# A change to a kernel

A Trainium2 kernel in raw Bass. Each change is traced through the code before it is run; then its result is given, and at the end why.

## The inputs

From the reference program:

~~~python
kernel_name = 'mk_seq_preln_d1_jaxref_r4_335a24'
~~~

The reference program's inputs, by name, type and shape:

~~~text
L0_attn_x: float32 [8, 1024, 256]
L0_attn_ln_g: float32 [256]
L0_attn_ln_b: float32 [256]
L0_attn_W_in: float32 [1024, 256]
L0_attn_conv_w: float32 [512, 4]
L0_attn_conv_b: float32 [512]
L0_attn_W_xp: float32 [48, 512]
L0_attn_W_dt: float32 [512, 16]
L0_attn_b_dt: float32 [512]
L0_attn_A_log: float32 [512, 16]
L0_attn_D: float32 [512]
L0_attn_W_out: float32 [256, 512]
L0_ffn_router_w: float32 [256, 8]
L0_ffn_router_b: float32 [8]
L0_ffn_we_gate: float32 [8, 256, 256]
L0_ffn_we_up: float32 [8, 256, 256]
L0_ffn_we_down: float32 [8, 256, 256]
~~~

## The kernel

This version passes the check below. Parts that the changes do not touch are left out, as marked.

~~~python
from contextlib import ExitStack
import numpy as np
import concourse.bass as bass
from concourse import mybir
F32 = mybir.dt.float32
U32 = mybir.dt.uint32
ALU = mybir.AluOpType
ACT = mybir.ActivationFunctionType
P = 128
BATCH, SEQ, DM = 8, 1024, 256
DI, NS, TAPS, RANK = 512, 16, 4, 16
NE = 8
T = 512
NQ = BATCH * SEQ // T
NT = T // P
DC = DM // P
CC = DI // P
R = 4
G = NS // R
J = P // 32
UN = CC * G
EPS = 1e-5
FT_X, FT_U, FT_Z, FT_XD, FT_DT = 0, DC, DC + CC, DC + 2 * CC, DC + 2 * CC + 1
FT = FT_DT + CC
TP_O, TP_A, TP_B, TP_E = 0, 1, 2, 3
EXPERT_PIECES = []
for _e in range(NE):
    EXPERT_PIECES += [("gu", _e, 0), ("gu", _e, 1)]
    if _e:
        EXPERT_PIECES.append(("down", _e - 1, 0))
EXPERT_PIECES.append(("down", NE - 1, 0))
TP = TP_E + len(EXPERT_PIECES)
RELEASE = []
for _k in range(TP):
    _who = "act" if _k == TP_A or (_k >= TP_E and EXPERT_PIECES[_k - TP_E][0] == "down") else "dve"
    RELEASE.append((_who, sum(r[0] == _who for r in RELEASE) + 1))
REL_N = {w: sum(r[0] == w for r in RELEASE) for w in ("act", "dve")}
DOWN_AT = {p[1]: TP_E + k for k, p in enumerate(EXPERT_PIECES) if p[0] == "down"}
def mamba_moe(nc, x, w_in, w_xp, w_dt, w_out, w_moe, chan, a_log, ln_gb, r_w, r_b, consts, out):
    with ExitStack() as ctx:
        def sb(name, shape, dt=F32):
            return ctx.enter_context(nc.sbuf_tensor(name, shape, dt))
        def sem(name):
            return ctx.enter_context(nc.semaphore(name))
# ... lines 45 to 59 left out
        w_e = sb("w_e", [P, 2, DC * 2 * DM + 2 * DM])
# ... lines 61 to 70 left out
        sz = sb("sz", [P, 2, CC, T])
# ... lines 72 to 84 left out
        x2 = sb("x2", [P, NT, DM])
# ... lines 86 to 95 left out
        fr = ctx.enter_context(nc.psum_tensor("fr", [P, 2, 512], F32))
        mo = ctx.enter_context(nc.psum_tensor("mo", [P, 2, 2, 512], F32))
        yps = ctx.enter_context(nc.psum_tensor("yps", [P, 2, 512], F32))
        bc_d = nc.dram_tensor("bc_d", (2 * NS, T), F32, kind="Internal").ap()
        dt_d = nc.dram_tensor("dt_d", (2, 2, CC, P, T), F32, kind="Internal").ap()
# ... lines 101 to 112 left out
        s_fr = sem("s_fr")
        s_fra = sem("s_fra")
        s_frd = sem("s_frd")
        s_xnT = sem("s_xnT")
        s_u = sem("s_u")
        s_tap = sem("s_tap")
        s_conv = sem("s_conv")
        s_uc = sem("s_uc")
        s_sz = sem("s_sz")
        s_xd = sem("s_xd")
        s_bcw = sem("s_bcw")
        s_abs = sem("s_abs")
        s_e = sem("s_e")
        s_l = sem("s_l")
        s_m = sem("s_m")
# ... lines 128 to 141 left out
        s_mo = sem("s_mo")
# ... lines 143 to 145 left out
        s_mv2 = sem("s_mv2")
# ... lines 147 to 153 left out
        s_wts = sem("s_wts")
        s_th = sem("s_th")
        s_ga = sem("s_ga")
        s_h = sem("s_h")
        s_sc = sem("s_sc")
        s_acc = sem("s_acc")
        s_we = [sem(f"s_we{i}") for i in range(2)]
        s_out = sem("s_out")
        LG = 9
        x_v = x.rearrange("b (h i p) d -> (b h) p i d", h=SEQ // T, p=P)
        out_v = out.rearrange("b (h i p) d -> (b h) p i d", h=SEQ // T, p=P)
        def chunk(v, q):
            return v[q] if isinstance(q, int) else v[bass.ds(q, 1)].rearrange("a p i d -> p (a i) d")
        def wait(eng, s, value):
            if isinstance(value, int) and value <= 0:
                return
            eng.wait_ge(s, value)
        def counts(eng, *values):
            return [v if isinstance(v, int) else eng.snap(eng.to_reg(v), min_val=0, max_val=1 << 15) for v in values]
        def steps(eng, step):
            step(0, 0, True, False)
            step(1, 1, True, True)
            with eng.Fori(0, (NQ - 4) // 2) as i:
                step(i * 2 + 2, 0, True, True)
                step(i * 2 + 3, 1, True, True)
            step(NQ - 2, 0, True, True)
            step(NQ - 1, 1, False, True)
            step(NQ, 0, None, True)
        def pieces(n):
            lo, hi = max(0, 2 * (n - 3)), min(len(EXPERT_PIECES), 2 * (n - 2))
            return range(lo, hi) if n >= 3 else range(0)
        block = ctx.enter_context(nc.Block())
        @block.sync
        def _(sp):
            for dst, src in ((w_in_s, w_in), (w_xp_s, w_xp), (w_dt_s, w_dt), (w_out_s, w_out), (chan_s, chan),
                             (a_s, a_log), (ln_s, ln_gb), (rw_s, r_w), (rb_s, r_b), (const_s, consts)):
                sp.dma_start(dst[:], src).then_inc(s_w, 16)
            def number(q):
                return q if isinstance(q, int) else sp.snap(q, min_val=0, max_val=NQ - 1)
            def load_x(q):
                at = number(q)
                wait(sp, s_xs, q)
                sp.dma_start(xin[:], chunk(x_v, at)).then_inc(s_x, 16)
            def store_bc(q):
                wait(sp, s_xd, q + 1)
                sp.dma_start(bc_d, xd[RANK:RANK + 2 * NS, :]).then_inc(s_bcw, 16)
            def load_bc(q, g):
                stored, used = counts(sp, 16 * q + 16, UN * q - G + g + 1)
                wait(sp, s_bcw, stored)
                wait(sp, s_dbu, used)
                wait(sp, s_hc, used)
                for dst, row in ((b_bc, 0), (c_bc, NS)):
                    for r in range(R):
                        src = bc_d[row + R * g + r:row + R * g + r + 1, :].to_broadcast([32, T])
                        sp.dma_start(dst[32 * r:32 * r + 32, g, :], src).then_inc(s_bc[g], 16)
            def store_dt(q, pq, c):
                wait(sp, s_dt, CC * q + c + 1)
                sp.dma_start(dt_d[pq, 0, c], dtb[:, c % 2, :]).then_inc(s_dtw[c % 2], 16)
                sp.dma_start(dt_d[pq, 1, c], dtub[:, c % 2, :]).then_inc(s_dtw[c % 2], 16)
            def load_rep(q, pq, c):
                stored, used = counts(sp, 32 * (2 * q + c // 2 + 1), G * (CC * q + c - 1))
                wait(sp, s_dtw[c % 2], stored)
                wait(sp, s_exp, used)
                wait(sp, s_dbu, used)
                for k, (dst, s) in enumerate(((rep_dt, s_rdt), (rep_dtu, s_rdtu))):
                    src = dt_d[pq, k, c].rearrange("(j d) t -> d j t", j=J)
                    for r in range(R):
                        sp.dma_start(dst[32 * r:32 * r + 32, c % 2], src).then_inc(s[c % 2], 16)
            def load_expert(q, e):
                wait(sp, s_mo, TP * (q if e >= 2 else q - 1) + DOWN_AT[(e - 2) % NE] + 1)
                sp.dma_start(w_e[:, e % 2, :], w_moe[e]).then_inc(s_we[e % 2], 16)
            def step(q, pq, front, tail):
                scan = front is not None
                if scan:
                    load_rep(q, pq, 1)
                if front:
                    load_x(q + 1)
                for n in range(UN):
                    if scan and n == 4:
                        load_rep(q, pq, 2)
                    if scan and n == 8:
                        load_rep(q, pq, 3)
                    if front and n == 9:
                        store_bc(q + 1)
                    if front and n in (10, 11, 12, 13):
                        store_dt(q + 1, 1 - pq, n - 10)
                    if front and n == 13:
                        load_rep(q + 1, 1 - pq, 0)
                    if front and n >= 13:
                        load_bc(q + 1, n - 13)
                    if tail:
                        for k in pieces(n):
                            kind, e, _ = EXPERT_PIECES[k]
                            if kind == "down" and e + 2 < NE:
                                load_expert(q - 1, e + 2)
                if front:
                    load_bc(q + 1, G - 1)
                if tail:
                    at = number(q - 1)
                    wait(sp, s_acc, NE * (q - 1) + NE)
                    sp.dma_start(chunk(out_v, at), x2[:]).then_inc(s_out, 16)
                if scan:
                    load_expert(q, 0)
                    load_expert(q, 1)
            load_x(0)
            store_bc(0)
            for g in range(G):
                load_bc(0, g)
            for c in range(CC):
                store_dt(0, 0, c)
            load_rep(0, 0, 0)
            steps(sp, step)
            sp.wait_ge(s_out, 16 * NQ)
        @block.tensor
        def _(pe):
            pe.wait_ge(s_w, 160)
            pe.wait_ge(s_init, 2)
            def front_tile(q, pq, k):
                wait(pe, s_fra, FT * q + k - 1)
                j = (k - 2) % FT
                if j >= FT_DT:
                    wait(pe, s_frd, CC * (q if k >= 2 else q - 1) + j - FT_DT + 1)
                return fr[:, (FT * pq + k) % 2, :]
            def transpose_x(q, pq):
                for c in range(DC):
                    dst = front_tile(q, pq, FT_X + c)
                    wait(pe, s_xn, q + 1)
                    for i in range(NT):
                        last = pe.transpose(dst[:, i * P:(i + 1) * P], xn[:, i, c * P:(c + 1) * P], ident)
                    last.then_inc(s_fr, 1)
            def in_proj(q, pq, k, ch):
                dst = front_tile(q, pq, k)
                wait(pe, s_xnT, DC * (q + 1))
                for c in range(DC):
                    last = pe.matmul(dst, w_in_s[:, c, ch * P:(ch + 1) * P], xnT[:, c, :], start=c == 0, stop=c == DC - 1)
                last.then_inc(s_fr, 1)
            def x_proj(q, pq):
                dst = front_tile(q, pq, FT_XD)
                wait(pe, s_uc, CC * (q + 1))
                for c in range(CC):
                    last = pe.matmul(dst[0:RANK + 2 * NS, :], w_xp_s[:, c, :], uc[:, pq, c, :], start=c == 0, stop=c == CC - 1)
                last.then_inc(s_fr, 1)
            def dt_proj(q, pq, c):
                dst = front_tile(q, pq, FT_DT + c)
                wait(pe, s_xd, q + 1)
                pe.matmul(dst, w_dt_s[:, c * P:(c + 1) * P], xd[:], start=True, stop=True).then_inc(s_fr, 1)
            def unit(q, n):
                c, g = n // G, n % G
                if g == 0:
                    wait(pe, s_yg, CC * q + c - 1)
                wait(pe, s_hc, UN * q + n + 1)
                for j in range(J):
                    last = pe.matmul(yps[32 * j:32 * j + 32, c % 2, :], sumsel, dA[:, n % 2, j, :],
                                     start=g == 0, stop=g == G - 1)
                last.then_inc(s_ymm, 1)
            def tail_pair(q, pq, k):
                who, count = RELEASE[(k - 2) % TP]
                wait(pe, s_moa if who == "act" else s_mod, REL_N[who] * (q if k >= 2 else q - 1) + count)
                return mo[:, (TP * pq + k) % 2]
            def out_proj(q, pq):
                dst = tail_pair(q, pq, TP_O).rearrange("p a (b d) -> p (a b) d", d=DM)
                wait(pe, s_yg, CC * (q + 1))
                for i in range(NT):
                    for c in range(CC):
                        last = pe.matmul(dst[:, i, :], sz[:, pq, c, i * P:(i + 1) * P], w_out_s[:, c, :],
                                         start=c == 0, stop=c == CC - 1)
                last.then_inc(s_mo, 1)
            def transpose_xf(q, pq):
                dst = tail_pair(q, pq, TP_A)
                wait(pe, s_xf, q + 1)
                for c in range(DC):
                    for i in range(NT):
                        last = pe.transpose(dst[:, c, i * P:(i + 1) * P], xf[:, i, c * P:(c + 1) * P], ident)
                last.then_inc(s_mo, 1)
            def router(q, pq):
                dst = tail_pair(q, pq, TP_B)
                wait(pe, s_xfT, q + 1)
                for i in range(NT):
                    for c in range(DC):
                        last = pe.matmul(dst[:, 0, i * NE:(i + 1) * NE], xfT[:, c, i * P:(i + 1) * P], rw_s[:, c, :],
                                         start=c == 0, stop=c == DC - 1)
                last.then_inc(s_mo, 1)
            def expert(q, pq, k):
                kind, e, f = EXPERT_PIECES[k]
                dst = tail_pair(q, pq, TP_E + k)
                w = w_e[:, e % 2, :]
                if kind == "gu":
                    wait(pe, s_we[e % 2], 16 * ((NE // 2) * q + e // 2 + 1))
                    for a in range(2):
                        for c in range(DC):
                            col = c * 2 * DM + a * DM + f * P
                            last = pe.matmul(dst[:, a, :], w[:, col:col + P], xfT[:, c, :], start=c == 0, stop=c == DC - 1)
                else:
                    wait(pe, s_h, 2 * (NE * q + e + 1))
                    rows = dst.rearrange("p a (b d) -> p (a b) d", d=DM)
                    for i in range(NT):
                        for f in range(2):
                            col = 2 * DC * DM + f * DM
                            last = pe.matmul(rows[:, i, :], hT[:, e % 2, f, i * P:(i + 1) * P], w[:, col:col + DM],
                                             start=f == 0, stop=f == 1)
                last.then_inc(s_mo, 1)
            def front_slot(q, pq, n):
                if n == 3:
                    transpose_x(q, pq)
                if n in (4, 5):
                    for c in (2 * n - 8, 2 * n - 7):
                        in_proj(q, pq, FT_U + c, c)
                if n == 7:
                    for c in range(CC):
                        in_proj(q, pq, FT_Z + c, CC + c)
                if n == 8:
                    x_proj(q, pq)
                if n in (9, 10, 11, 12):
                    dt_proj(q, pq, n - 9)
            def step(q, pq, front, tail):
                scan = front is not None
                for n in range(UN):
                    if tail:
                        if n == 0:
                            out_proj(q - 1, 1 - pq)
                        if n == 1:
                            transpose_xf(q - 1, 1 - pq)
                        if n == 2:
                            router(q - 1, 1 - pq)
                        for k in pieces(n):
                            expert(q - 1, 1 - pq, k)
                    if front:
                        front_slot(q + 1, 1 - pq, n)
                    if scan and n:
                        unit(q, n - 1)
                if scan:
                    unit(q, UN - 1)
            for n in range(UN):
                front_slot(0, 0, n)
            steps(pe, step)
        @block.scalar
        def _(act):
            act.wait_ge(s_w, 160)
            act.activation(a_s[:], a_s[:], ACT.Exp).then_inc(s_a, 1)
            act.wait_ge(s_a, 1)
            act.activation(a_s[:], a_s[:], ACT.Copy, scale=-1.0).then_inc(s_a, 1)
            act.wait_ge(s_a, 2)
            def take_x(q, pq):
                for c in range(DC):
                    wait(act, s_fr, FT * q + FT_X + c + 1)
                    act.activation(xnT[:, c, :], fr[:, (FT * pq + FT_X + c) % 2, :], ACT.Identity,
                                   scale=ln_s[:, 0, c:c + 1], bias=ln_s[:, 1, c:c + 1]).then_inc(s_xnT, 1)
                    act.wait_ge(s_xnT, DC * q + c + 1)
                    act.sem_inc(s_fra, 1)
            def take_u(q, pq, c):
                wait(act, s_fr, FT * q + FT_U + c + 1)
                wait(act, s_conv, CC * q + c - 1)
                act.activation(ubuf[:, c % 2, TAPS - 1:], fr[:, (FT * pq + FT_U + c) % 2, :], ACT.Copy).then_inc(s_u, 1)
                act.wait_ge(s_u, CC * q + c + 1)
                act.sem_inc(s_fra, 1)
            def silus(q, pq):
                for c in range(CC):
                    wait(act, s_conv, CC * q + c + 1)
                    act.activation(uc[:, pq, c, :], uc[:, pq, c, :], ACT.Silu, bias=chan_s[:, c, TAPS:TAPS + 1]).then_inc(s_uc, 1)
                for c in range(CC):
                    wait(act, s_fr, FT * q + FT_Z + c + 1)
                    act.activation(sz[:, pq, c, :], fr[:, (FT * pq + FT_Z + c) % 2, :], ACT.Silu).then_inc(s_sz, 1)
                    act.wait_ge(s_sz, CC * q + c + 1)
                    act.sem_inc(s_fra, 1)
            def take_xd(q, pq):
                wait(act, s_fr, FT * q + FT_XD + 1)
                wait(act, s_bcw, 16 * q)
                n = RANK + 2 * NS
                act.activation(xd[0:n, :], fr[0:n, (FT * pq + FT_XD) % 2, :], ACT.Copy).then_inc(s_xd, 1)
                act.wait_ge(s_xd, q + 1)
                act.sem_inc(s_fra, 1)
            def softplus(q, pq, c):
                v = CC * q + c
                wait(act, s_fr, FT * q + FT_DT + c + 1)
                wait(act, s_dt, v)
                act.activation(t_e[:], fr[:, (FT * pq + FT_DT + c) % 2, :], ACT.Abs,
                               bias=chan_s[:, c, TAPS + 1:TAPS + 2]).then_inc(s_abs, 1)
                act.wait_ge(s_abs, v + 1)
                act.sem_inc(s_fra, 1)
                act.activation(t_e[:], t_e[:], ACT.Exp, scale=-1.0).then_inc(s_e, 1)
                act.wait_ge(s_e, v + 1)
                wait(act, s_dtw[c % 2], 32 * (2 * q + c // 2))
                act.activation(dtb[:, c % 2, :], t_e[:], ACT.Ln, bias=1.0).then_inc(s_l, 1)
            def unit(q, n):
                c = n // G
                if n % G == 0:
                    wait(act, s_rdt[c % 2], 64 * (2 * q + c // 2 + 1))
                wait(act, s_ymm, UN * q + n - 1)
                for j in range(J):
                    last = act.activation(dA[:, n % 2, j, :], rep_dt[:, c % 2, j, :], ACT.Exp, scale=a_s[:, n, j:j + 1])
                last.then_inc(s_exp, 1)
            def take_xf(q, pq):
                wait(act, s_mo, TP * q + TP_A + 1)
                act.activation(xfT[:], mo[:, (TP * pq + TP_A) % 2], ACT.Copy).then_inc(s_xfT, 1)
                act.wait_ge(s_xfT, q + 1)
                act.sem_inc(s_moa, 1)
            def gap_exp(q):
                wait(act, s_gap, q + 1)
                act.activation(gap[:, :, 1], gap[:, :, 0], ACT.Exp).then_inc(s_ge, 1)
            def expert(q, pq, k):
                kind, e, f = EXPERT_PIECES[k]
                wait(act, s_mo, TP * q + TP_E + k + 1)
                src = mo[:, (TP * pq + TP_E + k) % 2]
                if kind == "gu":
                    wait(act, s_h, 2 * (NE * q + e) + f - 1)
                    act.activation(th[:, f, :], src[:, 0, :], ACT.Tanh, scale=0.5).then_inc(s_th, 1)
                else:
                    wait(act, s_acc, NE * q + e)
                    if e == 0:
                        wait(act, s_wts, q + 1)
                    rows = src.rearrange("p a (b d) -> p (a b) d", d=DM)
                    for i in range(NT):
                        last = act.activation(xf[:, i, :], rows[:, i, :], ACT.Copy, scale=wts[:, 1, i, e:e + 1])
                    last.then_inc(s_sc, 1)
                    act.wait_ge(s_sc, NE * q + e + 1)
                    act.sem_inc(s_moa, 1)
            def front_slot(q, pq, n):
                if n == 3:
                    take_x(q, pq)
                if n in (4, 5):
                    for c in (2 * n - 8, 2 * n - 7):
                        take_u(q, pq, c)
                if n == 7:
                    silus(q, pq)
                if n == 8:
                    take_xd(q, pq)
                if n in (9, 10, 11, 12):
                    softplus(q, pq, n - 9)
            def step(q, pq, front, tail):
                scan = front is not None
                for n in range(UN):
                    if tail:
                        if n == 1:
                            take_xf(q - 1, 1 - pq)
                        if n == 2:
                            gap_exp(q - 1)
                        for k in pieces(n):
                            expert(q - 1, 1 - pq, k)
                    if front:
                        front_slot(q + 1, 1 - pq, n)
                    if scan:
                        unit(q, n)
            for n in range(UN):
                front_slot(0, 0, n)
            steps(act, step)
        @block.vector
        def _(dve):
            dve.wait_ge(s_w, 160)
            def moments(k, src, done, bn):
                for i in range(NT):
                    last = dve.bn_stats(stats[:, k, i, :], src[:, i, :])
                last.then_inc(s_bn, 1)
                dve.wait_ge(s_bn, bn)
                dve.sem_inc(s_agg, 1)
                for i in range(NT):
                    last = dve.bn_aggr(mv[:, k, i, :], stats[:, k, i, :])
                last.then_inc(done, 1)
            def norm_x(q, pq):
                wait(dve, s_rs, q + 1)
                wait(dve, s_fr, FT * (q - 1) + FT_X + DC)
                for i in range(NT):
                    last = dve.tensor_scalar(xn[:, i, :], xin[:, i, :], mv[:, 0, i, 0:1], rst[:, 0, i, 1:2], ALU.subtract, ALU.mult)
                last.then_inc(s_y, 1)
                dve.wait_ge(s_y, q + 1)
                dve.tensor_tensor(xs[:, pq], xin[:], xn[:], ALU.add).then_inc(s_xs, 1)
                dve.wait_ge(s_xs, q + 1)
                for i in range(NT):
                    last = dve.tensor_scalar(xn[:, i, :], xn[:, i, :], rst[:, 0, i, 3:4], None, ALU.mult)
                last.then_inc(s_xn, 1)
            def conv(q, pq, c):
                v = CC * q + c
                ub, dst = ubuf[:, c % 2, :], uc[:, pq, c, :]
                wait(dve, s_conv, v - 1)
                if pq == 0:
                    dve.memset(ub[:, 0:TAPS - 1], 0.0).then_inc(s_tap, 1)
                else:
                    dve.tensor_copy(ub[:, 0:TAPS - 1], halo[:, c, :]).then_inc(s_tap, 1)
                dve.wait_ge(s_tap, 4 * v + 1)
                wait(dve, s_u, v + 1)
                dve.tensor_scalar(dst, ub[:, 0:T], chan_s[:, c, 0:1], None, ALU.mult).then_inc(s_tap, 1)
                for k in range(1, TAPS):
                    dve.wait_ge(s_tap, 4 * v + 1 + k)
                    ins = dve.scalar_tensor_tensor(dst, ub[:, k:k + T], chan_s[:, c, k:k + 1], dst, ALU.mult, ALU.add)
                    if k < TAPS - 1:
                        ins.then_inc(s_tap, 1)
                dve.tensor_copy(halo[:, c, :], ub[:, T:T + TAPS - 1]).then_inc(s_conv, 1)
            def softplus(q, pq, c):
                v = CC * q + c
                wait(dve, s_abs, v + 1)
                wait(dve, s_dt, v)
                dve.tensor_scalar(t_m[:], fr[:, (FT * pq + FT_DT + c) % 2, :], chan_s[:, c, TAPS + 1:TAPS + 2], 0.0,
                                  ALU.add, ALU.max).then_inc(s_frd, 1)
                wait(dve, s_e, v + 1)
                dve.tensor_scalar(t_r[:], t_e[:], 1.0, 1.0, ALU.add, ALU.subtract).then_inc(s_m, 1)
            def unit(q, pq, n):
                c, g = n // G, n % G
                if c == 0:
                    wait(dve, s_bc[g], 128 * (q + 1))
                wait(dve, s_exp, UN * q + n + 1)
                wait(dve, s_dbu, UN * q + n + 1)
                for j in range(J):
                    init = 0.0 if pq == 0 else carry[:, n, j:j + 1]
                    last = dve.tensor_tensor_scan(dA[:, n % 2, j, :], dA[:, n % 2, j, :], dBu[:, n % 2, j, :], init,
                                                  ALU.mult, ALU.add)
                last.then_inc(s_scan, 1)
                dve.wait_ge(s_scan, UN * q + n + 1)
                if pq == 0:
                    dve.tensor_copy(carry[:, n, :], dA[:, n % 2, :, T - 1]).then_inc(s_carry, 1)
                    dve.wait_ge(s_carry, UN // 2 * q + n + 1)
                dve.tensor_tensor(dA[:, n % 2], dA[:, n % 2], c_bc[:, g, :].unsqueeze(1).to_broadcast([P, J, T]),
                                  ALU.mult).then_inc(s_hc, 1)
            def gated(q, pq, c):
                wait(dve, s_ymm, UN * q + G * (c + 1))
                wait(dve, s_uc, CC * q + c + 1)
                dve.scalar_tensor_tensor(uc[:, pq, c, :], uc[:, pq, c, :], chan_s[:, c, TAPS + 2:TAPS + 3], yps[:, c % 2, :],
                                         ALU.mult, ALU.add).then_inc(s_yd, 1)
                dve.wait_ge(s_yd, CC * q + c + 1)
                wait(dve, s_sz, CC * q + c + 1)
                dve.tensor_tensor(sz[:, pq, c, :], uc[:, pq, c, :], sz[:, pq, c, :], ALU.mult).then_inc(s_yg, 1)
            def residual(q, pq):
                wait(dve, s_mo, TP * q + TP_O + 1)
                wait(dve, s_out, 16 * q)
                rows = mo[:, (TP * pq + TP_O) % 2].rearrange("p a (b d) -> p (a b) d", d=DM)
                dve.tensor_tensor(x2[:], rows, xs[:, pq], ALU.add).then_inc(s_x2, 1)
                dve.wait_ge(s_x2, q + 1)
                dve.sem_inc(s_mod, 1)
            def norm_x2(q):
                wait(dve, s_rs2, q + 1)
                for i in range(NT):
                    last = dve.tensor_scalar(xf[:, i, :], x2[:, i, :], mv[:, 1, i, 0:1], rst[:, 1, i, 1:2], ALU.subtract, ALU.mult)
                last.then_inc(s_xf, 1)
            def route(q, pq):
                link = [LG * q]
                def then(ins):
                    ins.then_inc(s_lg, 1)
                    link[0] = link[0] + 1
                    dve.wait_ge(s_lg, link[0])
                wait(dve, s_mo, TP * q + TP_B + 1)
                src = mo[:, (TP * pq + TP_B) % 2, 0, 0:NT * NE].rearrange("p (i e) -> p i e", e=NE)
                then(dve.tensor_tensor(lg[:], src, rb_s[:].unsqueeze(1).to_broadcast([P, NT, NE]), ALU.add))
                dve.sem_inc(s_mod, 1)
                for i in range(NT):
                    last = dve.max(mx[:, i, :], lg[:, i, :])
                then(last)
                dve.tensor_tensor(gap[:, :, 0], mx[:, :, 1], mx[:, :, 0], ALU.subtract).then_inc(s_gap, 1)
                for i in range(NT):
                    last = dve.max_index(ix[:, i, :], mx[:, i, :], lg[:, i, :])
                then(last)
                then(dve.tensor_copy(ixf[:], ix[:, :, 0:2]))
                wait(dve, s_ge, q + 1)
                then(dve.tensor_scalar(gap[:, :, 2], gap[:, :, 1], 1.0, 2.0, ALU.add, ALU.mult))
                then(dve.reciprocal(gap[:, :, 2], gap[:, :, 2]))
                then(dve.tensor_tensor(gap[:, :, 3], gap[:, :, 2], gap[:, :, 1], ALU.mult))
                for i in range(NT):
                    for s in range(2):
                        last = dve.tensor_scalar(wts[:, s, i, :], iota, ixf[:, i, s:s + 1], gap[:, i, 2 + s:3 + s],
                                                 ALU.is_equal, ALU.mult)
                then(last)
                then(dve.tensor_copy(ixf[:], ix[:, :, 0:2]))
                dve.tensor_tensor(wts[:, 1], wts[:, 0], wts[:, 1], ALU.add).then_inc(s_wts, 1)
            def expert(q, pq, k):
                kind, e, f = EXPERT_PIECES[k]
                if kind == "down":
                    return
                v = 2 * (NE * q + e) + f + 1
                src = mo[:, (TP * pq + TP_E + k) % 2]
                wait(dve, s_th, v)
                dve.scalar_tensor_tensor(th[:, f, :], th[:, f, :], 1.0, src[:, 0, :], ALU.add, ALU.mult).then_inc(s_ga, 1)
                dve.wait_ge(s_ga, v)
                dve.tensor_tensor(hT[:, e % 2, f, :], th[:, f, :], src[:, 1, :], ALU.mult).then_inc(s_h, 1)
                dve.wait_ge(s_h, v)
                dve.sem_inc(s_mod, 1)
            def front_slot(q, pq, n, tails):
                if n == 1:
                    wait(dve, s_x, 16 * (q + 1))
                    moments(0, xin, s_mv, q + tails + 1)
                if n == 2:
                    norm_x(q, pq)
                if n in (4, 5):
                    for c in (2 * n - 8, 2 * n - 7):
                        conv(q, pq, c)
                if n in (9, 10, 11, 12):
                    softplus(q, pq, n - 9)
            def step(q, pq, front, tail):
                scan = front is not None
                for n in range(UN):
                    if tail:
                        if n == 0:
                            residual(q - 1, 1 - pq)
                            moments(1, x2, s_mv2, (q + q + 1 if front is not None else 2 * NQ))
                        if n == 1:
                            norm_x2(q - 1)
                        if n == 2:
                            route(q - 1, 1 - pq)
                        for k in pieces(n):
                            expert(q - 1, 1 - pq, k)
                    if front:
                        front_slot(q + 1, 1 - pq, n, q)
                    if scan:
                        unit(q, pq, n)
                        if n % G == 0 and n:
                            gated(q, pq, n // G - 1)
                if scan:
                    gated(q, pq, CC - 1)
            for n in range(UN):
                front_slot(0, 0, n, 0)
            steps(dve, step)
        @block.gpsimd
        def _(pool):
            pool.memset(xd[:], 0.0).then_inc(s_init, 1)
# ... lines 664 to 666 left out
            def deviation(k, q, mvs, done):
                wait(pool, mvs, q + 1)
                base = (2 * q if k == 0 else 0)
                s = s_pow if k == 0 else s_pow2
                n = 5 if k == 0 else 1
                pool.tensor_tensor(rst[:, k, :, 0], mv[:, k, :, 1], eps[:], ALU.add).then_inc(s, 1)
                pool.wait_ge(s, n * q + 1)
                ins = pool.tensor_tensor(rst[:, k, :, 1], rst[:, k, :, 0], nhalf[:], ALU.pow)
                if k == 1:
                    ins.then_inc(done, 1)
                    return
                ins.then_inc(s, 1)
                pool.wait_ge(s, n * q + 2)
                pool.tensor_tensor(rst[:, k, :, 2], rst[:, k, :, 1], rst[:, k, :, 1], ALU.mult).then_inc(s, 1)
                pool.wait_ge(s, n * q + 3)
                pool.tensor_tensor(rst[:, k, :, 2], rst[:, k, :, 2], mv[:, k, :, 1], ALU.mult).then_inc(s, 1)
                pool.wait_ge(s, n * q + 4)
                pool.tensor_tensor(rst[:, k, :, 2], rst[:, k, :, 2], eps[:], ALU.add).then_inc(s, 1)
                pool.wait_ge(s, n * q + 5)
                pool.tensor_tensor(rst[:, k, :, 3], rst[:, k, :, 2], nhalf[:], ALU.pow).then_inc(done, 1)
            def softplus(q, pq, c):
                v = CC * q + c
                wait(pool, s_m, v + 1)
                pool.tensor_tensor(t_r[:], t_e[:], t_r[:], ALU.subtract).then_inc(s_sp, 1)
                wait(pool, s_l, v + 1)
                pool.wait_ge(s_sp, 3 * v + 1)
                pool.tensor_tensor(t_r[:], t_r[:], dtb[:, c % 2, :], ALU.add).then_inc(s_sp, 1)
                pool.wait_ge(s_sp, 3 * v + 2)
                pool.tensor_tensor(dtb[:, c % 2, :], t_r[:], t_m[:], ALU.add).then_inc(s_sp, 1)
                pool.wait_ge(s_sp, 3 * v + 3)
                wait(pool, s_uc, v + 1)
                pool.tensor_tensor(dtub[:, c % 2, :], dtb[:, c % 2, :], uc[:, pq, c, :], ALU.mult).then_inc(s_dt, 1)
            def unit(q, n):
                c, g = n // G, n % G
                if g == 0:
                    wait(pool, s_rdtu[c % 2], 64 * (2 * q + c // 2 + 1))
                if c == 0:
                    wait(pool, s_bc[g], 128 * (q + 1))
                wait(pool, s_scan, UN * q + n - 1)
                pool.tensor_tensor(dBu[:, n % 2], rep_dtu[:, c % 2], b_bc[:, g, :].unsqueeze(1).to_broadcast([P, J, T]),
                                   ALU.mult).then_inc(s_dbu, 1)
            def add_expert(q, e):
                wait(pool, s_sc, NE * q + e + 1)
                if e:
                    wait(pool, s_acc, NE * q + e)
                pool.tensor_tensor(x2[:], x2[:], xf[:], ALU.add).then_inc(s_acc, 1)
            def step(q, pq, front, tail):
                scan = front is not None
                for n in range(UN):
                    if tail:
                        if n == 0:
                            deviation(1, q - 1, s_mv2, s_rs2)
                        for k in pieces(n):
                            if EXPERT_PIECES[k][0] == "down":
                                add_expert(q - 1, EXPERT_PIECES[k][1])
                    if front:
                        if n == 1:
                            deviation(0, q + 1, s_mv, s_rs)
                        if n in (9, 10, 11, 12):
                            softplus(q + 1, 1 - pq, n - 9)
                    if scan:
                        unit(q, n)
            deviation(0, 0, s_mv, s_rs)
            for c in range(CC):
                softplus(0, 0, c)
            steps(pool, step)
def program(nc, args):
    mamba_moe(nc, *args)
def kernel(**inputs):
    import concourse.bacc as bacc
    from concourse.bass_utils import run_bass_kernel_spmd
    i = {k[3:]: np.asarray(v) for k, v in inputs.items()}
    def rows(a, k):
        return a.reshape(k, P, -1).transpose(1, 0, 2)
    def cols(a, k):
        return a.reshape(k, P).T
# ... lines 743 to 751 left out
    consts = np.concatenate([np.eye(P), lane[:, None] % 32 == np.arange(32)[None, :],
                             np.tile(np.arange(NE), (P, 1))], axis=1).astype(np.float32)
# ... lines 754 to 769 left out
    args = [nc.dram_tensor(f"in_{k}", a.shape, mybir.dt.from_np(a.dtype), kind="ExternalInput").ap()
            for k, a in arrays.items()]
    args.append(nc.dram_tensor("out_0", (BATCH, SEQ, DM), F32, kind="ExternalOutput").ap())
# ... lines 773 to 778 left out
~~~

## The check

Each version is built for the chip and then run in the instruction-level simulator with its race detector on. The run must end, and the outputs must be finite and agree with the reference within bounds. A version can fail by a data race, a semaphore race, a deadlock, NaN or inf, wrong values, a read of memory that it has not written, or a refusal by the build. The simulator fills memory that was never written with NaN and refuses most reads of bytes that still belong to an earlier tile. The race detector takes semaphore waits and drains, with what follows from them, as order. Queue order serves between TensorE's matmuls and transposes, except in the row-tile case below; on another engine it does not order a compute instruction's write after an earlier compute instruction's read, whatever the distance. It also counts as data races, when nothing orders them, two engines on one PSUM bank and 32-partition quadrant, reads included; two matmuls from different row tiles of one tiling mode into one bank and quadrant; and two Pool instructions in which different Q7 cores both read or both write the same 16 partitions, the cores being counted from each operand's start partition. A wait on an engine's compute instruction covers its earlier compute instructions. Most reads of SBUF or PSUM bytes last written under another tensor's name are refused, padding included.

## Change 1, to the kernel above

~~~diff
--- before.py
+++ after.py
@@ -20,7 +20,7 @@
 J = P // 32
 UN = CC * G
 EPS = 1e-5
-FT_X, FT_U, FT_Z, FT_XD, FT_DT = 0, DC, DC + CC, DC + 2 * CC, DC + 2 * CC + 1
+FT_X, FT_Z, FT_U, FT_XD, FT_DT = 0, DC, DC + CC, DC + 2 * CC, DC + 2 * CC + 1
 FT = FT_DT + CC
 TP_O, TP_A, TP_B, TP_E = 0, 1, 2, 3
 EXPERT_PIECES = []
@@ -35,7 +35,8 @@
     _who = "act" if _k == TP_A or (_k >= TP_E and EXPERT_PIECES[_k - TP_E][0] == "down") else "dve"
     RELEASE.append((_who, sum(r[0] == _who for r in RELEASE) + 1))
 REL_N = {w: sum(r[0] == w for r in RELEASE) for w in ("act", "dve")}
-DOWN_AT = {p[1]: TP_E + k for k, p in enumerate(EXPERT_PIECES) if p[0] == "down"}
+PAIR_AT = {p: TP_E + k for k, p in enumerate(EXPERT_PIECES)}
+FIRST, LAST = 5, 15
 def mamba_moe(nc, x, w_in, w_xp, w_dt, w_out, w_moe, chan, a_log, ln_gb, r_w, r_b, consts, out):
     with ExitStack() as ctx:
         def sb(name, shape, dt=F32):
@@ -118,6 +119,7 @@
         s_tap = sem("s_tap")
         s_conv = sem("s_conv")
         s_uc = sem("s_uc")
+        s_z = sem("s_z")
         s_sz = sem("s_sz")
         s_xd = sem("s_xd")
         s_bcw = sem("s_bcw")
@@ -157,7 +159,8 @@
         s_h = sem("s_h")
         s_sc = sem("s_sc")
         s_acc = sem("s_acc")
-        s_we = [sem(f"s_we{i}") for i in range(2)]
+        s_wgu = [sem(f"s_wgu{i}") for i in range(2)]
+        s_wdn = [sem(f"s_wdn{i}") for i in range(2)]
         s_out = sem("s_out")
         LG = 9
         x_v = x.rearrange("b (h i p) d -> (b h) p i d", h=SEQ // T, p=P)
@@ -180,8 +183,10 @@
             step(NQ - 1, 1, False, True)
             step(NQ, 0, None, True)
         def pieces(n):
-            lo, hi = max(0, 2 * (n - 3)), min(len(EXPERT_PIECES), 2 * (n - 2))
-            return range(lo, hi) if n >= 3 else range(0)
+            if not FIRST <= n < LAST:
+                return range(0)
+            k = len(EXPERT_PIECES)
+            return range(k * (n - FIRST) // (LAST - FIRST), k * (n - FIRST + 1) // (LAST - FIRST))
         block = ctx.enter_context(nc.Block())
         @block.sync
         def _(sp):
@@ -219,9 +224,11 @@
                     src = dt_d[pq, k, c].rearrange("(j d) t -> d j t", j=J)
                     for r in range(R):
                         sp.dma_start(dst[32 * r:32 * r + 32, c % 2], src).then_inc(s[c % 2], 16)
-            def load_expert(q, e):
-                wait(sp, s_mo, TP * (q if e >= 2 else q - 1) + DOWN_AT[(e - 2) % NE] + 1)
-                sp.dma_start(w_e[:, e % 2, :], w_moe[e]).then_inc(s_we[e % 2], 16)
+            def load_expert(q, e, kind):
+                piece = ("gu", (e - 2) % NE, 1) if kind == "gu" else ("down", (e - 2) % NE, 0)
+                wait(sp, s_mo, TP * (q if e >= 2 else q - 1) + PAIR_AT[piece] + 1)
+                lo, hi = (0, DC * 2 * DM) if kind == "gu" else (DC * 2 * DM, DC * 3 * DM)
+                sp.dma_start(w_e[:, e % 2, lo:hi], w_moe[e, :, lo:hi]).then_inc((s_wgu if kind == "gu" else s_wdn)[e % 2], 16)
             def step(q, pq, front, tail):
                 scan = front is not None
                 if scan:
@@ -235,17 +242,18 @@
                         load_rep(q, pq, 3)
                     if front and n == 9:
                         store_bc(q + 1)
-                    if front and n in (10, 11, 12, 13):
-                        store_dt(q + 1, 1 - pq, n - 10)
-                    if front and n == 13:
-                        load_rep(q + 1, 1 - pq, 0)
+                    if front and n >= 11:
+                        if n == 13:
+                            load_rep(q + 1, 1 - pq, 0)
+                        if n < 15:
+                            store_dt(q + 1, 1 - pq, n - 11)
                     if front and n >= 13:
                         load_bc(q + 1, n - 13)
                     if tail:
                         for k in pieces(n):
-                            kind, e, _ = EXPERT_PIECES[k]
-                            if kind == "down" and e + 2 < NE:
-                                load_expert(q - 1, e + 2)
+                            kind, e, f = EXPERT_PIECES[k]
+                            if e + 2 < NE and (kind, f) != ("gu", 0):
+                                load_expert(q - 1, e + 2, kind)
                 if front:
                     load_bc(q + 1, G - 1)
                 if tail:
@@ -253,8 +261,9 @@
                     wait(sp, s_acc, NE * (q - 1) + NE)
                     sp.dma_start(chunk(out_v, at), x2[:]).then_inc(s_out, 16)
                 if scan:
-                    load_expert(q, 0)
-                    load_expert(q, 1)
+                    for e in range(2):
+                        load_expert(q, e, "gu")
+                        load_expert(q, e, "down")
             load_x(0)
             store_bc(0)
             for g in range(G):
@@ -338,12 +347,13 @@
                 dst = tail_pair(q, pq, TP_E + k)
                 w = w_e[:, e % 2, :]
                 if kind == "gu":
-                    wait(pe, s_we[e % 2], 16 * ((NE // 2) * q + e // 2 + 1))
+                    wait(pe, s_wgu[e % 2], 16 * ((NE // 2) * q + e // 2 + 1))
                     for a in range(2):
                         for c in range(DC):
                             col = c * 2 * DM + a * DM + f * P
                             last = pe.matmul(dst[:, a, :], w[:, col:col + P], xfT[:, c, :], start=c == 0, stop=c == DC - 1)
                 else:
+                    wait(pe, s_wdn[e % 2], 16 * ((NE // 2) * q + e // 2 + 1))
                     wait(pe, s_h, 2 * (NE * q + e + 1))
                     rows = dst.rearrange("p a (b d) -> p (a b) d", d=DM)
                     for i in range(NT):
@@ -353,36 +363,36 @@
                                              start=f == 0, stop=f == 1)
                 last.then_inc(s_mo, 1)
             def front_slot(q, pq, n):
+                if n == 2:
+                    transpose_x(q, pq)
                 if n == 3:
-                    transpose_x(q, pq)
-                if n in (4, 5):
-                    for c in (2 * n - 8, 2 * n - 7):
-                        in_proj(q, pq, FT_U + c, c)
-                if n == 7:
                     for c in range(CC):
                         in_proj(q, pq, FT_Z + c, CC + c)
-                if n == 8:
+                if n in (4, 5, 6, 7):
+                    in_proj(q, pq, FT_U + n - 4, n - 4)
+                if n == 9:
                     x_proj(q, pq)
-                if n in (9, 10, 11, 12):
-                    dt_proj(q, pq, n - 9)
+                if n in (10, 11, 12, 13):
+                    dt_proj(q, pq, n - 10)
             def step(q, pq, front, tail):
                 scan = front is not None
                 for n in range(UN):
+                    if n and scan:
+                        unit(q, n - 1)
+                    if n == 0 and tail:
+                        unit(q - 1, UN - 1)
                     if tail:
-                        if n == 0:
+                        if n == 1:
                             out_proj(q - 1, 1 - pq)
-                        if n == 1:
+                        if n == 4:
                             transpose_xf(q - 1, 1 - pq)
-                        if n == 2:
+                        if n == 5:
                             router(q - 1, 1 - pq)
+                    if front:
+                        front_slot(q + 1, 1 - pq, n)
+                    if tail:
                         for k in pieces(n):
                             expert(q - 1, 1 - pq, k)
-                    if front:
-                        front_slot(q + 1, 1 - pq, n)
-                    if scan and n:
-                        unit(q, n - 1)
-                if scan:
-                    unit(q, UN - 1)
             for n in range(UN):
                 front_slot(0, 0, n)
             steps(pe, step)
@@ -406,15 +416,17 @@
                 act.activation(ubuf[:, c % 2, TAPS - 1:], fr[:, (FT * pq + FT_U + c) % 2, :], ACT.Copy).then_inc(s_u, 1)
                 act.wait_ge(s_u, CC * q + c + 1)
                 act.sem_inc(s_fra, 1)
+            def take_z(q, pq):
+                for c in range(CC):
+                    wait(act, s_fr, FT * q + FT_Z + c + 1)
+                    act.activation(sz[:, pq, c, :], fr[:, (FT * pq + FT_Z + c) % 2, :], ACT.Copy).then_inc(s_z, 1)
+                    act.wait_ge(s_z, CC * q + c + 1)
+                    act.sem_inc(s_fra, 1)
             def silus(q, pq):
+                act.activation(sz[:, pq], sz[:, pq], ACT.Silu).then_inc(s_sz, 1)
                 for c in range(CC):
                     wait(act, s_conv, CC * q + c + 1)
                     act.activation(uc[:, pq, c, :], uc[:, pq, c, :], ACT.Silu, bias=chan_s[:, c, TAPS:TAPS + 1]).then_inc(s_uc, 1)
-                for c in range(CC):
-                    wait(act, s_fr, FT * q + FT_Z + c + 1)
-                    act.activation(sz[:, pq, c, :], fr[:, (FT * pq + FT_Z + c) % 2, :], ACT.Silu).then_inc(s_sz, 1)
-                    act.wait_ge(s_sz, CC * q + c + 1)
-                    act.sem_inc(s_fra, 1)
             def take_xd(q, pq):
                 wait(act, s_fr, FT * q + FT_XD + 1)
                 wait(act, s_bcw, 16 * q)
@@ -468,33 +480,38 @@
                     act.wait_ge(s_sc, NE * q + e + 1)
                     act.sem_inc(s_moa, 1)
             def front_slot(q, pq, n):
+                if n == 2:
+                    take_x(q, pq)
                 if n == 3:
-                    take_x(q, pq)
-                if n in (4, 5):
-                    for c in (2 * n - 8, 2 * n - 7):
-                        take_u(q, pq, c)
-                if n == 7:
+                    take_z(q, pq)
+                if n in (4, 5, 6, 7):
+                    take_u(q, pq, n - 4)
+                if n == 8:
                     silus(q, pq)
-                if n == 8:
+                if n == 9:
                     take_xd(q, pq)
-                if n in (9, 10, 11, 12):
-                    softplus(q, pq, n - 9)
+                if n in (10, 11, 12, 13):
+                    softplus(q, pq, n - 10)
             def step(q, pq, front, tail):
                 scan = front is not None
                 for n in range(UN):
+                    if scan and n + 1 < UN:
+                        unit(q, n + 1)
+                    if front and n + 1 == UN:
+                        unit(q + 1, 0)
                     if tail:
-                        if n == 1:
+                        if n == 4:
                             take_xf(q - 1, 1 - pq)
-                        if n == 2:
+                        if n == 5:
                             gap_exp(q - 1)
+                    if front:
+                        front_slot(q + 1, 1 - pq, n)
+                    if tail:
                         for k in pieces(n):
                             expert(q - 1, 1 - pq, k)
-                    if front:
-                        front_slot(q + 1, 1 - pq, n)
-                    if scan:
-                        unit(q, n)
             for n in range(UN):
                 front_slot(0, 0, n)
+            unit(0, 0)
             steps(act, step)
         @block.vector
         def _(dve):
@@ -556,6 +573,8 @@
                     last = dve.tensor_tensor_scan(dA[:, n % 2, j, :], dA[:, n % 2, j, :], dBu[:, n % 2, j, :], init,
                                                   ALU.mult, ALU.add)
                 last.then_inc(s_scan, 1)
+            def weigh(q, pq, n):
+                g = n % G
                 dve.wait_ge(s_scan, UN * q + n + 1)
                 if pq == 0:
                     dve.tensor_copy(carry[:, n, :], dA[:, n % 2, :, T - 1]).then_inc(s_carry, 1)
@@ -568,7 +587,7 @@
                 dve.scalar_tensor_tensor(uc[:, pq, c, :], uc[:, pq, c, :], chan_s[:, c, TAPS + 2:TAPS + 3], yps[:, c % 2, :],
                                          ALU.mult, ALU.add).then_inc(s_yd, 1)
                 dve.wait_ge(s_yd, CC * q + c + 1)
-                wait(dve, s_sz, CC * q + c + 1)
+                wait(dve, s_sz, q + 1)
                 dve.tensor_tensor(sz[:, pq, c, :], uc[:, pq, c, :], sz[:, pq, c, :], ALU.mult).then_inc(s_yg, 1)
             def residual(q, pq):
                 wait(dve, s_mo, TP * q + TP_O + 1)
@@ -624,37 +643,42 @@
                 dve.wait_ge(s_h, v)
                 dve.sem_inc(s_mod, 1)
             def front_slot(q, pq, n, tails):
-                if n == 1:
+                if n == 0:
                     wait(dve, s_x, 16 * (q + 1))
                     moments(0, xin, s_mv, q + tails + 1)
                 if n == 2:
                     norm_x(q, pq)
-                if n in (4, 5):
-                    for c in (2 * n - 8, 2 * n - 7):
-                        conv(q, pq, c)
-                if n in (9, 10, 11, 12):
-                    softplus(q, pq, n - 9)
+                if n in (4, 5, 6, 7):
+                    conv(q, pq, n - 4)
+                if n in (10, 11, 12, 13):
+                    softplus(q, pq, n - 10)
             def step(q, pq, front, tail):
                 scan = front is not None
                 for n in range(UN):
+                    if scan:
+                        unit(q, pq, n)
+                    if tail:
+                        for k in list(pieces(n))[:1]:
+                            expert(q - 1, 1 - pq, k)
+                    if scan:
+                        weigh(q, pq, n)
+                        if n % G == 0 and n:
+                            gated(q, pq, n // G - 1)
                     if tail:
                         if n == 0:
+                            gated(q - 1, 1 - pq, CC - 1)
+                    if front:
+                        front_slot(q + 1, 1 - pq, n, q - 1 if tail else 0)
+                    if tail:
+                        if n == 2:
                             residual(q - 1, 1 - pq)
-                            moments(1, x2, s_mv2, (q + q + 1 if front is not None else 2 * NQ))
-                        if n == 1:
+                            moments(1, x2, s_mv2, (2 * q + 2 if front else NQ + q))
+                        if n == 4:
                             norm_x2(q - 1)
-                        if n == 2:
+                        if n == 5:
                             route(q - 1, 1 - pq)
-                        for k in pieces(n):
+                        for k in list(pieces(n))[1:]:
                             expert(q - 1, 1 - pq, k)
-                    if front:
-                        front_slot(q + 1, 1 - pq, n, q)
-                    if scan:
-                        unit(q, pq, n)
-                        if n % G == 0 and n:
-                            gated(q, pq, n // G - 1)
-                if scan:
-                    gated(q, pq, CC - 1)
             for n in range(UN):
                 front_slot(0, 0, n, 0)
             steps(dve, step)
@@ -713,22 +737,25 @@
             def step(q, pq, front, tail):
                 scan = front is not None
                 for n in range(UN):
+                    if scan and n + 1 < UN:
+                        unit(q, n + 1)
+                    if front and n + 1 == UN:
+                        unit(q + 1, 0)
                     if tail:
-                        if n == 0:
+                        if n == 3:
                             deviation(1, q - 1, s_mv2, s_rs2)
-                        for k in pieces(n):
+                        for k in pieces(n - 1):
                             if EXPERT_PIECES[k][0] == "down":
                                 add_expert(q - 1, EXPERT_PIECES[k][1])
                     if front:
                         if n == 1:
                             deviation(0, q + 1, s_mv, s_rs)
-                        if n in (9, 10, 11, 12):
-                            softplus(q + 1, 1 - pq, n - 9)
-                    if scan:
-                        unit(q, n)
+                        if n in (10, 11, 12, 13):
+                            softplus(q + 1, 1 - pq, n - 10)
             deviation(0, 0, s_mv, s_rs)
             for c in range(CC):
                 softplus(0, 0, c)
+            unit(0, 0)
             steps(pool, step)
 def program(nc, args):
     mamba_moe(nc, *args)
~~~

### Trace

1. Hunks in order.
- FT order becomes X, Z, U, XD, DT (`fr` tiles, s_fr, s_fra).
- `DOWN_AT` becomes `PAIR_AT`; `FIRST, LAST = 5, 15`.
- New semaphores s_z, s_wgu[2], s_wdn[2]; s_we goes.
- `pieces(n)` spreads 24 pieces over n=5..14.
- SP: `load_expert` split into gu and down columns of w_e; `store_dt` at n=11..14, with `load_rep(q+1,.,0)` before it at n=13.
- PE: wait on s_wdn; front slots moved; `unit(q, n-1)` moved to the head of the iteration; out_proj, transpose_xf and router at n=1, 4, 5.
- ACT: new `take_z` (sz, s_z); one Silu over `sz[:, pq]`, s_sz once per q; units one ahead; take_xf and gap_exp at n=4, 5.
- DVE: `unit` split into `unit` and `weigh`; the first piece of each n goes between them; moments(0) at n=0; residual at 2, norm_x2 at 4, route at 5; last gated moved to the next step.
- Pool: units one ahead, deviation(1) at n=3, add_expert one iteration later.

2. Are the `fr` tiles still released in order? FT = 15, tiles X 0-1, Z 2-5, U 6-9, XD 10, DT 11-14. ACT increments s_fra in take_x, take_z, take_u, take_xd, softplus: 2, 4, 4, 1, 4, the same order. PE issues the same order over n=2, 3, 4-7, 9, 10-13. `front_tile` waits for k-1 releases, meaning tile k-2. The order closes it.

3. Does `take_z(q+1)` overwrite `sz[:, 1-pq]` before `out_proj(q-1, 1-pq)` has read it? take_z waits s_fr for an in_proj that PE issues at n=3, after out_proj at n=1. Matmuls complete in program order and a wait covers earlier ones. The Silu follows `act.wait_ge(s_z, CC * q + c + 1)` for every c. Gated now waits s_sz at q+1, one increment per q. No conflict.

4. One-ahead units. ACT at n issues unit n+1, waiting s_ymm at UN*q+n, which is unit n-1 on the same dA slot; PE issues that at the head of n, waiting s_hc at UN*q+n, from DVE weigh(n-1). Across the step edge, unit(q+1,0) waits s_ymm 16q+15, given by PE unit 14 at n=15. Pool's unit n+1 waits s_scan 16q+n, scan n-1. These waits point only to earlier work.

5. The s_bn counts. NQ = 16. Prologue 1; step 0: 1+0+1 = 2; step 1: 2+0+1 = 3, then 2*1+2 = 4; step 2: 5, 6; step 14: 15+13+1 = 29, then 30; step 15: 16+15 = 31; step 16: 32. The sequence is exact.

6. w_e split. The gu load waits for the `("gu", e-2, 1)` piece, the last reader of columns 0..1023; the down load waits for the down piece, reader of 1024..1535. PE waits `16 * ((NE // 2) * q + e // 2 + 1)` on each semaphore, one DMA per expert. In the SP stores, ACT's `wait(act, s_dtw[c % 2], ...)` before Ln keeps the c=2 and c=3 stores behind c=0 and c=1, so the waits are not ambiguous.

7. Now the pieces. pieces(5) = range(24*0//10, 24*1//10) = 0, 1: ("gu",0,0) and ("gu",0,1). pieces(7) = 4..6, pieces(14) = 21..23.
Can the DVE take its first piece at n=5 before route? Its order in step 1 (q=1, tail True), n=5 is:
- `unit(q, pq, n)`;
- `for k in list(pieces(n))[:1]: expert(q - 1, 1 - pq, k)`, so k=0, kind gu, executing `wait(dve, s_th, v)` with v = 2*(8*0+0)+0+1 = 1;
- weigh, front_slot;
- `if n == 5: route(q - 1, 1 - pq)`.
So route lies behind s_th ≥ 1.

8. Who raises s_th? Only ACT's `expert`, in its gu branch. ACT at n=5 runs:
- unit(1, 6);
- `if n == 5: gap_exp(q - 1)`, which executes `wait(act, s_gap, q + 1)`, here s_gap ≥ 1;
- front_slot(2, 0, 5);
- `for k in pieces(n): expert(...)`, where Tanh raises s_th.
So s_th lies behind s_gap ≥ 1.

9. Who raises s_gap? Only `dve.tensor_tensor(gap[:, :, 0], ...).then_inc(s_gap, 1)` inside route. Route for q=0 is called only at DVE step 1, n=5, behind the k=0 piece. No earlier call could have raised s_gap, because step 0 has tail False. DVE waits s_th, ACT waits s_gap, and each increment stands after the other's wait on its own in-order queue. This is a cycle that no timing breaks.

10. Does everything up to that point run? Step 1, n=0: PE finishes unit(0,15), DVE gated(0,3), out_proj at n=1, norm_x(2) and residual(0) at n=2, deviation at Pool n=3, norm_x2 and transpose_xf at n=4, router at PE n=5 after ACT's take_xf at n=4. PE piece 0 is pair index 3; it waits for the release of TP_A by ACT, present. So s_mo reaches piece 0 but ACT is stuck before it. No earlier block prevents arrival.

11. A second fault in the same loop: at n=2 DVE calls front_slot first, so `norm_x(q+1, 1-pq)` writes `xs[:, 1-pq]`, then `residual(q-1, 1-pq)` reads `xs[:, pq]` with the same slot. Token tile q-1 gets the residual of q+1. The declaration of xs is left out, but both indices are equal. That gives wrong finite values in x2, ordered by s_xs and thus no race. It shows only at the output comparison.

12. A third: s_mod counts assume TP_B before gu0 (counts 2 and 3), while DVE would release gu0 before route. PE's piece 1, waiting for count 2, could then overwrite the logits' pair. It needs the k=0 piece to complete on DVE, which step 9 excludes, so it is never met.

13. Other places: add_expert(6) at Pool n=15 comes after unit(q+1,0), which depends on SP n=13 and scan 14, both earlier; d7 on ACT waits on it without a cycle. hT, th and xf keep their waits.

14. Ranking: the ACT/DVE cycle at step 1, n=5 is certain and halts the run before any output can be compared, ahead of the xs overwrite. The s_mod miscount is unreachable. The forecast is a deadlock.

Verdict before the run: it deadlocks (chance of passing: 2 in 100).

### Result

The version deadlocked.

~~~text
DeadlockException: Deadlock detected!
simulate(): machine quiescent with 32 timeline(s) still parked — deadlock:
  core 0 I-1424: parked on SemWait { wait: SyncWait { sync_type: semaphore, id: 155, ant_name: Some("s_xf"), wait_mode: sem_ge_imm, wait_value: Some(1), wait_reg: None }, receive_overhead_ns: 29 }
  core 0 I-253: parked on SemWait { wait: SyncWait { sync_type: semaphore, id: 148, ant_name: Some("s_mo"), wait_mode: sem_ge_imm, wait_value: Some(5), wait_reg: None }, receive_overhead_ns: 0 }
  core 0 I-4094: parked on SemWait { wait: SyncWait { sync_type: semaphore, id: 148, ant_name: Some("s_mo"), wait_mode: sem_ge_imm, wait_value: Some(2), wait_reg: None }, receive_overhead_ns: 8 }
  core 0 I-6420: parked on SemWait { wait: SyncWait { sync_type: semaphore, id: 116, ant_name: Some("s_u"), wait_mode: sem_ge_imm, wait_value: Some(9), wait_reg: None }, receive_overhead_ns: 7 }
[cut]
~~~

## Trying a fix

The message's waits meet at n=4 of step 1, before the cycle of steps 7 to 9. PE waits s_xf 1 in `transpose_xf(0)`; ACT waits s_mo 2 in `take_xf(0)`, ahead of `take_u(2)`; DVE's `conv(2)` waits s_u 9, ahead of `norm_x2(0)`, which raises s_xf. SP's s_mo 5, the load behind ("gu", 0, 1), merely follows. The change set this off by putting DVE's `front_slot` before the tail's calls, while PE and ACT put it after theirs. The same order runs norm_x before residual and overwrites xs (step 11). A repair needs residual, norm_x2 and route ahead of `front_slot`, and at n=FIRST both pieces behind route, which also restores the s_mod order. Moving DVE matches the two queues that already agree.

~~~diff
--- before.py
+++ after.py
@@ -659,5 +659,5 @@
                         unit(q, pq, n)
                     if tail:
-                        for k in list(pieces(n))[:1]:
+                        for k in list(pieces(n))[:int(n > FIRST)]:
                             expert(q - 1, 1 - pq, k)
                     if scan:
@@ -668,7 +668,4 @@
                         if n == 0:
                             gated(q - 1, 1 - pq, CC - 1)
-                    if front:
-                        front_slot(q + 1, 1 - pq, n, q - 1 if tail else 0)
-                    if tail:
                         if n == 2:
                             residual(q - 1, 1 - pq)
@@ -678,5 +675,8 @@
                         if n == 5:
                             route(q - 1, 1 - pq)
-                        for k in list(pieces(n))[1:]:
+                    if front:
+                        front_slot(q + 1, 1 - pq, n, q - 1 if tail else 0)
+                    if tail:
+                        for k in list(pieces(n))[int(n > FIRST):]:
                             expert(q - 1, 1 - pq, k)
             for n in range(UN):
~~~

At n=4 norm_x2 raises s_xf before conv waits s_u; at n=5 route raises s_gap before any s_th wait. Residual finishes, through its s_x2 wait, before norm_x overwrites xs. The s_bn counts stay exact, since moments(0) is still at n=0 and moments(1) at n=2, and s_mod again follows pair order. The remaining risk is a hidden fault near n=13 to 15, where ACT's last down piece waits on Pool's next iteration, or one in left-out lines. A pass is likely. Chance of passing: 85 in 100.

The patched version passed the check.

The run confirms that the patched order ends, without a race and with outputs within bounds; it was not run on a chip. It cures the cycle and adds no semaphore wait. It moves two things against the failing version: at n=5 piece 0 no longer sits between `unit` and `weigh` on DVE, and the next tile's `front_slot` stands behind the tail calls at n=2, 4 and 5. No run tested a hunk alone, so the xs and s_mod repairs are unproven singly.

## Why change 1 failed

The rule that decides it is that a wait holds everything behind it on its engine. Before the change DVE called norm_x2 at n=1, three iterations ahead of the first conv. The Trainium skill's page on PSUM calls the ScalarE and VectorE queues strict FIFO and says matmuls run in program order, so a chip would hang too (not run).

The trace in hindsight. The outcome was right, but the first stop was another cycle. Steps 7 to 9 found route behind the k=0 piece at n=5, a cycle that is real in the code but was never reached. Step 10 is false: "No earlier block prevents arrival" skips the conv call at n=4 that stands ahead of norm_x2(0), and s_mo never reaches piece 0, since PE stops in `transpose_xf(0)`. Step 14 is false in "the ACT/DVE cycle at step 1, n=5 is certain and halts the run": the halt is at n=4, among DVE, ACT and PE.

Step 11's xs overwrite and step 12's s_mod miscount follow from the code but were not shown by the failing run. The patched version has neither, nor the n=5 cycle: residual precedes norm_x, and route precedes the first piece.

To carry over. When calls are reordered inside a per-iteration schedule shared by several in-order engines, write each engine's calls for one iteration in order and follow every wait to its producer, starting from the earliest iteration with moved calls. Here n=4, where norm_x2 stood behind conv, had to be checked before n=5.
